# A change to a kernel

A Trainium2 kernel in raw Bass. Each change is traced through the code before it is run; then its result is given, and at the end why.

## The inputs

From the reference program:

~~~python
kernel_name = 'mk_xattn_ffn_d2_seqx_r8_a0d6be'
~~~

The reference program's inputs, by name, type and shape:

~~~text
x: float32 [32, 64, 256]
ctx_2048: float32 [32, 64, 256]
L0_xattn_W_q: float32 [64, 512]
L0_xattn_W_kv: float32 [64, 1024]
L0_xattn_W_out: float32 [512, 64]
L0_xattn_b_out: float32 [64]
L0_ffn_Wg: float32 [256, 8]
L0_ffn_W1: float32 [8, 256, 352]
L0_ffn_W3: float32 [8, 256, 352]
L0_ffn_W2: float32 [8, 352, 256]
L0_ffn_sw1: float32 [256, 352]
L0_ffn_sw3: float32 [256, 352]
L0_ffn_sw2: float32 [352, 256]
L1_xattn_wq: float32 [256, 2048]
L1_xattn_wk: float32 [256, 512]
L1_xattn_wv: float32 [256, 512]
L1_xattn_wo: float32 [2048, 256]
L1_xattn_wk_ctx: float32 [256, 512]
L1_xattn_wv_ctx: float32 [256, 512]
L1_xattn_q_norm_w: float32 [128]
L1_xattn_k_norm_w: float32 [128]
L1_ffn_gate_w: float32 [256, 8]
L1_ffn_w_gate: float32 [8, 256, 176]
L1_ffn_w_up: float32 [8, 256, 176]
L1_ffn_w_down: float32 [8, 176, 256]
~~~

## The kernel

This version passes the check below. Parts that the changes do not touch are left out, as marked.

~~~python
from contextlib import ExitStack
import numpy as np
# ... lines 3 to 8 stand in the diff
AX = mybir.AxisListType
P = 128
NB = 32
S = 64
D = 256
TILES = NB * S // P
LN_EPS = 1e-5
class Scope:
    def __init__(self, nc, ctx):
        self.nc, self.ctx = nc, ctx
    def sb(self, name, shape, dt=F32):
        return self.ctx.enter_context(self.nc.sbuf_tensor(name, shape, dt))
    def ps(self, name, shape, dt=F32):
        return self.ctx.enter_context(self.nc.psum_tensor(name, shape, dt))
    def sem(self, name):
        sem = self.ctx.enter_context(self.nc.semaphore(name))
        SPENT.append(sem)
        return sem
SPENT = []
def clear_spent(nc, live):
    with nc.Block() as block:
        @block.gpsimd
        def _(pool):
            for sem in SPENT:
                if not any(sem is other for other in live):
                    pool.sem_clear(sem)
    SPENT.clear()
def wait(eng, sem, value):
    if isinstance(value, int) and value <= 0:
        return
    eng.wait_ge(sem, value)
# ... lines 40 to 42 left out
    def exists(self, i, j):
        return not isinstance(i, int) or 0 <= self.body * i + j < self.steps
# ... lines 45 to 54 left out
        for j in range(self.body):
            step(turns - 1, j)
        for j in range(self.lag):
            step(turns + j // self.body, j % self.body)
H0 = 8
E0 = 64
def first_weights(nc, W_q, W_kv, W_out, b_out, x, x_all, x_loaded, ident, score_w, out_w, bias0):
    scale = float(E0) ** -0.5
    with ExitStack() as ctx:
        s = Scope(nc, ctx)
# ... lines 65 to 70 stand in the diff
        w_loaded = s.sem("w_loaded")
        zeroed = s.sem("zeroed")
        ident_ready = s.sem("ident_ready")
        turned = s.sem("turned")
        wT_ready = s.sem("wT_ready")
        products = s.sem("products")
        stored = s.sem("stored")
        with nc.Block() as block:
            @block.sync
            def _(sp):
                sp.dma_start(w_in[:, 0:512], W_q).then_inc(w_loaded, 16)
                sp.dma_start(w_in[:, 512:1536], W_kv).then_inc(w_loaded, 16)
                sp.dma_start(wo_in[:], W_out.rearrange("(p k) n -> k p n", k=P)).then_inc(w_loaded, 16)
                for b in range(2):
                    sp.dma_start(bias0[b * S:(b + 1) * S, :],
                                 b_out.rearrange("(d o) -> d o", o=1)).then_inc(w_loaded, 16)
                xt = x.rearrange("(t b) d n -> (b d) t n", b=2)
                for c in range(4):
                    sp.dma_start(x_all[:, 4 * c:4 * c + 4, :], xt[:, 4 * c:4 * c + 4, :]).then_inc(x_loaded, 16)
            @block.gpsimd
            def _(pool):
                nc.gpsimd.memset(ident[:], 0.0).then_inc(zeroed, 1)
# ... lines 93 to 99 stand in the diff
                pe.wait_ge(ident_ready, 1)
                for c in range(12):
                    last = nc.tensor.transpose(ps_t[:, c, :], w_in[:, c * P:(c + 1) * P], ident[0:E0, 0:E0])
                last.then_inc(turned, 1)
                pe.wait_ge(wT_ready, 1)
                for h in range(H0):
                    r, pair = E0 * (h % 2), h // 2
                    for b in range(2):
                        nc.tensor.matmul(ps_a[b * E0:(b + 1) * E0, h % 2, pair, :], wT[r:r + E0, pair, :],
                                         wT[r:r + E0, 4 + pair, :], start=True, stop=True)
                for h in range(H0):
                    r, pair = E0 * (h % 2), h // 2
                    last = nc.tensor.matmul(ps_b[r:r + E0, h % 2, pair, :], wT[r:r + E0, 8 + pair, :],
                                            wo_in[r:r + E0, pair, :], start=True, stop=True)
                last.then_inc(products, 1)
            @block.vector
            def _(dve):
# ... lines 117 to 128 stand in the diff
def rows_rstd_stage(nc, x_all, x_loaded, mean_var, rstd, label):
    with ExitStack() as ctx:
        s = Scope(nc, ctx)
        stats = s.sb(f"stats_{label}", [P, TILES, 6])
        std = s.sb(f"std_{label}", [P, TILES])
        stats_done = s.sem(f"stats_done_{label}")
        var_done = s.sem(f"var_done_{label}")
        eps_done = s.sem(f"eps_done_{label}")
        sqrt_done = s.sem(f"sqrt_done_{label}")
        rstd_done = s.sem(f"rstd_done_{label}")
# ... lines 139 to 146 left out
                    dve.wait_ge(stats_done, t + 1)
                    nc.vector.bn_aggr(mean_var[:, t, :], stats[:, t, :]).then_inc(var_done, 1)
                dve.wait_ge(var_done, TILES)
                nc.vector.tensor_scalar(std[:], mean_var[:, :, 1], LN_EPS, None, ALU.add).then_inc(eps_done, 1)
                dve.wait_ge(sqrt_done, 1)
                nc.vector.reciprocal(rstd[:], rstd[:]).then_inc(rstd_done, 1)
            @block.scalar
            def _(act):
                act.wait_ge(eps_done, 1)
                nc.scalar.activation(rstd[:], std[:], ACT.Sqrt).then_inc(sqrt_done, 1)
# ... lines 157 to 170 stand in the diff
        probs = s.sb("probs", [P, 4, 4, D])
        probs_T = room[:, 0:8, :].rearrange("p (u r k) n -> p u r k n", u=2, r=2)
# ... lines 173 to 184 stand in the diff
        scores_done = s.sem("scores_done")
        max_ready = s.sem("max_ready")
        exp_ready = s.sem("exp_ready")
        rden_ready = s.sem("rden_ready")
        probs_ready = s.sem("probs_ready")
        turned = s.sem("probs_turned")
        turned_a = s.sem("turned_copied_by_act")
        turned_d = s.sem("turned_copied_by_dve")
        pv_done = s.sem("pv_done")
        heads_ready = s.sem("heads_ready")
# ... lines 195 to 201 stand in the diff
            return 2 * i + j // UNITS
        with nc.Block() as block:
            @block.sync
            def _(sp):
# ... lines 206 to 213 stand in the diff
                with sp.Fori(1, TILES // 2) as i:
                    for k in range(2):
# ... lines 216 to 223 stand in the diff
                    nc.gpsimd.tensor_tensor(p3, p3, rden[:, j % 4, :].unsqueeze(2).to_broadcast([P, 4, D]),
                                            ALU.mult).then_inc(probs_ready, 1)
# ... lines 226 to 241 stand in the diff
                    pe.wait_ge(ctx_loaded[k], 48 * (i + (j // BODY0) + 1))
                    wait(pe, x_updated, 2 * (t - 1))
                    wait(pe, heads_ready, BODY0 * i + j - UNITS - 3)
                    for c in range(2):
                        last = nc.tensor.transpose(ps_o[:, 1, c * P:(c + 1) * P],
                                                   ctx_tile[:, k, c * P:(c + 1) * P], ident[:])
# ... lines 248 to 261 stand in the diff
                    pe.wait_ge(probs_ready, g + 1)
                    wait(pe, turned_a, g)
                    wait(pe, turned_d, g)
                    for r in range(2):
                        for kb in range(2):
                            for qb in range(2):
                                last = nc.tensor.transpose(ps_pT[:, r, kb, qb * P:(qb + 1) * P],
                                                           probs[:, j % 4, 2 * r + qb, kb * P:(kb + 1) * P], ident[:])
                    last.then_inc(turned, 1)
                def values(i, j):
                    g, k, b = BODY0 * i + j, j // UNITS % 2, j % 2
                    pe.wait_ge(turned_a, g + 1)
                    pe.wait_ge(turned_d, g + 1)
                    pe.wait_ge(ctxT_ready, tile_of(i, j) + 1)
                    wait(pe, heads_ready, g)
                    if (j - 1) % UNITS >= UNITS - 2:
                        wait(pe, x_updated, 2 * tile_of(i, j - 1) + (j - 1) % 2 + 1)
                    if j % UNITS == 2:
                        pe.wait_ge(ctxT_ready, turn.at_most(tile_of(i, j) + 2, TILES))
                    for kb in range(2):
                        for r in range(2):
                            last = nc.tensor.matmul(ps_o[r * E0:(r + 1) * E0, 0, :],
                                                    ctx_T[:, k, kb, b * E0:(b + 1) * E0],
# ... lines 285 to 287 left out
                def output(i, j):
                    t, b = tile_of(i, j), j % 2
                    pe.wait_ge(heads_ready, BODY0 * i + j + 1)
                    wait(pe, x_updated, 2 * t + b)
                    for pr in range(4):
                        last = nc.tensor.matmul(ps_o[b * E0:(b + 1) * E0, 1, :], out_w[:, pr, :],
                                                heads[:, b, pr, :], start=(pr == 0), stop=(pr == 3),
                                                skip_group_check=True)
                    last.then_inc(out_done, 1)
                def step(i, j):
                    if exists(i, j):
# ... lines 299 to 305 stand in the diff
                    if exists(i, j - 2):
                        turn_probs(i, j - 2)
                    if exists(i, j - 3):
# ... lines 309 to 315 stand in the diff
                def copy_context(i, j):
                    t = tile_of(i, j)
# ... lines 318 to 323 stand in the diff
                    wait(act, turned, g - 3)
                    for c in range(4):
                        last = nc.scalar.activation(probs[:, j % 4, c, :], ps_s[:, j % 2, c, :], ACT.Exp,
                                                    bias=neg_max[:, j % 4, c:c + 1], scale=1.0,
                                                    accum_out=den[:, j % 4, c:c + 1])
                    last.then_inc(exp_ready, 1)
                def copy_turned(i, j):
                    g = BODY0 * i + j
                    act.wait_ge(turned, g + 1)
                    wait(act, pv_done, g - 1)
                    nc.scalar.copy(probs_T[:, j % 2, 0], ps_pT[:, 0]).then_inc(turned_a, 1)
                def copy_heads(i, j):
                    t, b = tile_of(i, j), j % 2
                    act.wait_ge(pv_done, BODY0 * i + j + 1)
                    wait(act, out_done, 2 * (t - 1) + b + 1)
                    nc.scalar.copy(heads[:, b, j // 2 % 4, :], ps_o[:, 0, :]).then_inc(heads_ready, 1)
# ... lines 340 to 366 stand in the diff
                    wait(dve, exp_ready, g - 3)
                    nc.vector.tensor_reduce(neg_max[:, j % 4, :], ps_s[:, j % 2], AX.X, ALU.max,
                                            negate=True).then_inc(max_ready, 1)
                def copy_turned(i, j):
                    g = BODY0 * i + j
                    dve.wait_ge(turned, g + 1)
                    wait(dve, pv_done, g - 1)
                    nc.vector.tensor_copy(probs_T[:, j % 2, 1], ps_pT[:, 1]).then_inc(turned_d, 1)
                def denominators(i, j):
                    g = BODY0 * i + j
                    dve.wait_ge(exp_ready, g + 1)
                    wait(dve, probs_ready, g - 3)
                    nc.vector.reciprocal(rden[:, j % 4, :], den[:, j % 4, :]).then_inc(rden_ready, 1)
                def update(i, j):
                    t, b = tile_of(i, j), j % 2
                    r = slice(b * S, (b + 1) * S)
                    dve.wait_ge(out_done, 2 * t + b + 1)
                    nc.vector.scalar_tensor_tensor(x_all[r, t, :], ps_o[r, 1, :], bias0[r, 0:1], x_all[r, t, :],
                                                   ALU.add, ALU.add).then_inc(x_updated, 1)
# ... lines 386 to 403 stand in the diff
CHUNKS0 = [(0, 128), (128, 128), (256, 96)]
CAP = NB * S // E
SLOTS = E * CAP
FAR = 2 * SLOTS
def load_first_experts(eng, W1, W3, W2, w13, w2, loaded):
    for k in range(2):
        rows = slice(k * P, (k + 1) * P)
        for h, w in enumerate((W1, W3)):
            eng.dma_start(w13[:, k, :, h * HID0:(h + 1) * HID0],
# ... lines 413 to 423 left out
def logits_stage(nc, label, x_all, mean_var, rstd, ident, gate_w, gate_loaded, xn_all, logits):
    with ExitStack() as ctx:
        s = Scope(nc, ctx)
        rows = s.sb(f"rows_{label}", [P, 2, D])
        xT = s.sb(f"xT_{label}", [P, 2, D])
        ps_x = s.ps(f"ps_x_{label}", [P, 2, 512])
        ps_l = s.ps(f"ps_l_{label}", [P, 512])
# ... lines 431 to 437 left out
        exists = turn.exists
        with nc.Block() as block:
            @block.vector
            def _(dve):
                def step(i, j):
                    if exists(i, j):
                        t = 2 * i + j
                        wait(dve, turned, t - 1)
                        nc.vector.tensor_scalar(rows[:, j, :], x_all[:, t, :], mean_var[:, t, 0:1],
                                                column(rstd, t), ALU.subtract, ALU.mult).then_inc(rows_ready, 1)
# ... lines 448 to 473 left out
            def _(act):
                def step(i, j):
                    if exists(i, j):
# ... lines 477 to 479 left out
                        nc.scalar.copy(xT[:, j, :], ps_x[:, j, 0:D]).then_inc(xT_ready, 1)
# ... lines 481 to 485 left out
        self.eng, self.sem, self.n = eng, sem, 0
# ... lines 487 to 490 left out
def pick_first(link, nc, from_eight, values, best, ranked, rank, one_hot):
    wide = lambda a: a.unsqueeze(2).to_broadcast([P, TILES, E])
    per_expert = from_eight[:].unsqueeze(1).to_broadcast([P, TILES, E])
    link(nc.vector.tensor_reduce(best[:], values[:], AX.X, ALU.max))
    link(nc.vector.tensor_tensor(ranked[:], values[:], wide(best[:]), ALU.is_equal))
    link(nc.vector.tensor_tensor(ranked[:], ranked[:], per_expert, ALU.mult))
    link(nc.vector.tensor_reduce(rank[:], ranked[:], AX.X, ALU.min))
    link(nc.vector.tensor_tensor(one_hot[:], per_expert, wide(rank[:]), ALU.is_equal))
def first_routing(nc, logits, scatter_at, gather_at, gate):
    with ExitStack() as ctx:
        s = Scope(nc, ctx)
        BF = mybir.dt.bfloat16
        wide = lambda a: a.unsqueeze(2).to_broadcast([P, TILES, E])
# ... lines 504 to 518 left out
        ps_c = s.ps("r_ps_c", [P, 512])
# ... lines 520 to 526 left out
        with nc.Block() as block:
# ... lines 528 to 538 left out
            def _(dve):
# ... lines 540 to 543 left out
                nc.vector.tensor_tensor(shifted[:], logits[:], wide(best[:]), ALU.subtract).then_inc(shift_ready, 1)
# ... lines 545 to 548 left out
                link(nc.vector.tensor_tensor(ranked[:], one_hot[:], ps_c[:, 0:TILES * E].rearrange("p (t e) -> p t e", e=E),
                                             ALU.mult))
                link(nc.vector.tensor_reduce(pos[:], ranked[:], AX.X, ALU.add))
                link(nc.vector.tensor_scalar(keep[:], pos[:], float(CAP), None, ALU.is_le))
                link(nc.vector.tensor_tensor(gate[:], gate[:], keep[:], ALU.mult))
                link(nc.vector.tensor_scalar(slot[:], rank[:], float(CAP), float(E * CAP - 1), ALU.mult, ALU.add))
                link(nc.vector.tensor_tensor(slot[:], slot[:], pos[:], ALU.add))
                link(nc.vector.tensor_tensor(idx[:, 0, :], slot[:], far[:], ALU.subtract))
                link(nc.vector.tensor_tensor(idx[:, 0, :], idx[:, 0, :], keep[:], ALU.mult))
                link(nc.vector.tensor_tensor(idx[:, 0, :], idx[:, 0, :], far[:], ALU.add))
                link(nc.vector.tensor_scalar(idx[:, 1, :], slot[:], float(-(SLOTS - 1)), None, ALU.add))
                link(nc.vector.tensor_tensor(idx[:, 1, :], idx[:, 1, :], keep[:], ALU.mult))
# ... lines 561 to 577 left out
def first_ffn(nc, label, ident, weights, weights_loaded, x_all=None, xn_all=None, table=None, results=None, extra_pool=None):
    w13_of, w2_of = weights
    with ExitStack() as ctx:
        s = Scope(nc, ctx)
        rows = s.sb(f"rows_{label}", [P, 2, D])
        xT = s.sb(f"xT_{label}", [P, 2, D])
        hid = s.sb(f"hid_{label}", [P, 2, HID0])
        hT = s.sb(f"hT_{label}", [P, 2, 3, P])
        y = s.sb(f"y_{label}", [P, 2, D])
        ps_x = s.ps(f"ps_x_{label}", [P, 512])
        ps_h = s.ps(f"ps_h_{label}", [P, 2, 2, 512])
        ps_hT = s.ps(f"ps_hT_{label}", [P, 512])
        ps_y = s.ps(f"ps_y_{label}", [P, 512])
# ... lines 591 to 600 left out
        stored = [s.sem(f"stored{k}_{label}") for k in range(2)]
        each = 16 if table is not None else 1
        turn = Turns(2, TILES, 4, 2)
        exists = turn.exists
        with nc.Block() as block:
# ... lines 606 to 608 left out
            def _(sp):
                if table is None:
                    return
                def step(i, j):
# ... lines 613 to 616 left out
                    if exists(i, j - 3):
                        n = 2 * i + j - 3
                        sp.wait_ge(y_used, n + 1)
                        sp.dma_start(results[n], y[:, (j - 3) % 2, :]).then_inc(stored[(j - 3) % 2], 16)
# ... lines 621 to 625 left out
                for k in range(2):
                    sp.wait_ge(stored[k], 16 * TILES // 2)
            @block.tensor
            def _(pe):
# ... lines 630 to 653 left out
                def down(i, j):
# ... lines 655 to 657 left out
                    for c, (r0, w) in enumerate(CHUNKS0):
                        last = nc.tensor.matmul(ps_y[:, 0:D], hT[0:w, m, c, :], w2_of(i + j // 2, c)[0:w, :],
# ... lines 660 to 673 left out
            def _(act):
                def step(i, j):
                    if exists(i, j):
# ... lines 677 to 679 left out
                        nc.scalar.copy(xT[:, j, :], ps_x[:, 0:D]).then_inc(xT_ready, 1)
                    if exists(i, j - 2):
# ... lines 682 to 685 left out
                        nc.scalar.copy(hT[0:w, j, 2, :], ps_hT[0:w, 2 * P:3 * P])
                        nc.scalar.copy(hT[:, j, 0:2, :], ps_hT[:, 0:2 * P].rearrange("p (c n) -> p c n", c=2)).then_inc(hT_ready, 1)
# ... lines 688 to 695 left out
            def _(dve):
                def step(i, j):
# ... lines 698 to 701 left out
                    if exists(i, j - 1):
                        n, m = 2 * i + j - 1, (j - 1) % 2
                        dve.wait_ge(silu_ready, n + 1)
                        nc.vector.tensor_tensor(hid[:, m, :], hid[:, m, :], ps_h[:, m, 1, 0:HID0], ALU.mult).then_inc(hid_ready, 1)
                    if exists(i, j - 2):
                        n = 2 * i + j - 2
                        dve.wait_ge(y_done, n + 1)
                        if table is None:
                            nc.vector.tensor_tensor(x_all[:, n, :], x_all[:, n, :], ps_y[:, 0:D], ALU.add).then_inc(y_used, 1)
                        else:
                            wait(dve, stored[j], 16 * (i - 1))
                            nc.vector.tensor_copy(y[:, j, :], ps_y[:, 0:D]).then_inc(y_used, 1)
                turn.run(dve, step)
def first_experts(nc, x_all, mean_var, rstd, ident, Wg, shared_weights, w13, w2, loaded, table, results, table_zeroed,
                  prefetch):
    with ExitStack() as ctx:
        s = Scope(nc, ctx)
        xn_all = s.sb("xn_all_f", [P, TILES, D])
# ... lines 720 to 725 left out
        s2 = s.sb("s2", [P, 3, D])
# ... lines 727 to 750 left out
        with nc.Block() as block:
# ... lines 752 to 758 left out
            def _(dve):
                for t in range(TILES):
                    dve.wait_ge(gathered[t], 16)
                    nc.vector.scalar_tensor_tensor(x_all[:, t, :], xn_all[:, t, :], gate[:, t:t + 1], x_all[:, t, :],
                                                   ALU.mult, ALU.add).then_inc(added, 1)
H1 = 16
GROUPS = 4
DH = 128
HG = H1 // GROUPS
KEYS = 2 * S
# ... lines 769 to 780 left out
def rope_stage(nc, rope, q_norm, k_norm, tables, mask):
    with ExitStack() as ctx:
# ... lines 783 to 789 left out
        with nc.Block() as block:
            @block.sync
            def _(sp):
                for b in range(2):
                    sp.dma_start(angle[b * S:(b + 1) * S], rope.rearrange("c s d -> s c d")).then_inc(angle_loaded, 16)
                for n, v in enumerate((q_norm, k_norm)):
                    sp.dma_start(w[:, n, :], v.rearrange("(o d) -> o d", o=1).to_broadcast([P, DH])).then_inc(angle_loaded, 16)
            @block.vector
            def _(dve):
                dve.wait_ge(angle_loaded, 64)
                half = DH // 2
                link = Chain(dve, steps)
                link(nc.vector.tensor_scalar(w[:, 0, :], w[:, 0, :], float(DH) ** -0.5, None, ALU.mult))
                for n in range(2):
                    link(nc.vector.tensor_tensor(tables[:, n, 0, :], w[:, n, :], angle[:, 0, :], ALU.mult))
                    for a in range(2):
                        o = 1 - a
                        link(nc.vector.tensor_tensor(tables[:, n, 1, a * half:(a + 1) * half], w[:, n, o * half:(o + 1) * half],
                                                     angle[:, 1, a * half:(a + 1) * half], ALU.mult))
                link(nc.vector.tensor_copy(tables[0:S, 1, 0, :], w[0:S, 1, :]))
                link(nc.vector.memset(tables[0:S, 1, 1, :], 0.0))
            @block.gpsimd
            def _(pool):
                nc.gpsimd.memset(mask[:], 0.0).then_inc(zeros, 1)
                pool.wait_ge(zeros, 1)
                for h in range(2):
                    own = mask[h * S:(h + 1) * S, :, S:KEYS]
                    nc.gpsimd.affine_select(out=own, in_=own, compare_op=ALU.is_ge, fill=MASKED, base=0,
                                            pattern=[[0, 4], [-1, S]], channel_multiplier=1).then_inc(masked, 1)
def second_attention(nc, ctx_in, x_all, mean_var, rstd, ident, q_w, kv_w, o_w, loaded, tables, mask, prefetch):
    with ExitStack() as ctx:
# ... lines 821 to 824 left out
        rows = s.sb("a_rows", [P, 2, 2, D])
# ... lines 826 to 834 left out
        qT = s.sb("a_qT", [P, 2, GROUPS, 2, HG, S])
# ... lines 836 to 840 left out
        heads = s.sb("a_heads", [P, 2, HG, 2, S])
        ps_p = [s.ps(f"a_ps_p{n}", [P, 512]) for n in range(2)]
        ps_r = s.ps("a_ps_r", [P, 512])
        ps_s = s.ps("a_ps_s", [P, 4, KEYS])
        ps_pT = s.ps("a_ps_pT", [P, 4, P])
        ps_o = s.ps("a_ps_o", [P, 2, HG, S])
        ps_y = s.ps("a_ps_y", [P, 512])
        ps_x = s.ps("a_ps_x", [P, 512])
        ident_cast = s.sem("ident_cast")
        ctx_loaded = [s.sem(f"a_ctx_loaded{k}") for k in range(2)]
        xn_ready = s.sem("a_xn_ready")
# ... lines 852 to 864 left out
        scores_done = s.sem("a_scores_done")
# ... lines 866 to 876 left out
        exists = turn.exists
        src_tile = ctx_in.rearrange("(t b) d n -> (b d) t n", b=2)
# ... lines 879 to 882 left out
        with nc.Block() as block:
            @block.sync
            def _(sp):
                for k in range(2):
                    sp.dma_start(rows[:, k, 1, :], src_tile[:, k, :]).then_inc(ctx_loaded[k], 16)
                prefetch(sp)
                with sp.Fori(1, TILES // 2) as i:
                    for k in range(2):
                        sp.wait_ge(rows_turned, 2 * i + k - 1)
                        sp.dma_start(rows[:, k, 1, :], src_tile[:, 2 * i + k, :]).then_inc(ctx_loaded[k], 16)
            @block.gpsimd
            def _(pool):
                nc.gpsimd.memset(eps[:], RMS_EPS)
                nc.gpsimd.tensor_copy(ident_b[:], ident[:]).then_inc(ident_cast, 1)
                def rope(i, j, n):
# ... lines 898 to 902 left out
                    nc.gpsimd.tensor_tensor(turned_cos[:, n], turned_cos[:, n],
                                            inv_rms[:, 2 * (j % 2) + n, :].unsqueeze(2).to_broadcast([P, HG, DH]),
                                            ALU.mult).then_inc(roped[n], 1)
                def normalise(i, j):
                    u, m = BODY1 * i + j, j % 2
                    pool.wait_ge(rden_ready, u + 1)
                    nc.gpsimd.tensor_tensor(probs[:, m], probs[:, m], rden[:, m, :].unsqueeze(2).to_broadcast([P, 4, KEYS]),
                                            ALU.mult).then_inc(probs_ready, 1)
# ... lines 911 to 919 left out
            def _(pe):
                def turn_rows(i, j):
                    t, k = 2 * i + j // GROUPS, j // GROUPS % 2
                    pe.wait_ge(xn_ready, t + 1)
                    pe.wait_ge(ctx_loaded[k], 16 * (i + j // BODY1 + 1))
# ... lines 925 to 930 left out
                def project(i, j, n):
# ... lines 932 to 937 left out
                    if j % GROUPS < 2:
                        kind = 2 * (j % GROUPS)
                        for part in range(2):
                            for c in range(2):
                                last = nc.tensor.matmul(ps_p[n][part * S:(part + 1) * S, :],
                                                        rowsT[:, k, 1 - part, c, n * S:(n + 1) * S],
                                                        kv_w[:, kind + part, c, :], start=(c == 0), stop=(c == 1),
# ... lines 945 to 958 left out
                def score(i, j):
# ... lines 960 to 963 left out
                    nc.tensor.matmul(ps_s[:].rearrange("p a b -> p (a b)"), ident_b[:], mask[:].rearrange("p a b -> p (a b)"),
                                     start=True, stop=False)
                    for b in range(2):
                        for m in range(2):
                            last = nc.tensor.matmul(ps_s[:, 2 * b + m, :],
                                                    qT[:, k, g, b, 2 * m:2 * m + 2, :].rearrange("p h s -> p (h s)"),
                                                    kT[:, k, b, g, :], start=False, stop=(b == 1 and m == 1))
                    last.then_inc(scores_done, 1)
# ... lines 972 to 989 left out
                def output(i, j):
# ... lines 991 to 994 left out
                    for h in range(HG):
                        last = nc.tensor.matmul(ps_y[:, 0:D], heads[:, j % 2, h].rearrange("p b s -> p (b s)"),
# ... lines 997 to 1023 left out
            def _(act):
                def copy_rows(i, j):
# ... lines 1026 to 1028 left out
                    nc.scalar.copy(rowsT[:, k].rearrange("p a c n -> p (a c n)"), ps_x[:]).then_inc(rowsT_ready, 1)
                def keep_values(i, j, n):
# ... lines 1031 to 1033 left out
                    nc.scalar.copy(v[:, k, n, :], ps_p[n][:]).then_inc(v_kept[n], 1)
# ... lines 1035 to 1039 left out
                def inverse(i, j, n):
                    r, c = rope_steps(i, j), 2 * (j % 2) + n
                    act.wait_ge(summed[n], r + 1)
                    nc.scalar.activation(log_sq[:, c, :], mean_sq[:, c, :], ACT.Ln, bias=eps[:, 0:1],
                                         scale=1.0 / DH).then_inc(log_done, 1)
                    act.wait_ge(log_done, 2 * r + n + 1)
                    wait(act, roped[n], r - 1)
                    nc.scalar.activation(inv_rms[:, c, :], log_sq[:, c, :], ACT.Exp, scale=-0.5).then_inc(inv_ready[n], 1)
                def keep_rope(i, j, n):
                    k, r = j // GROUPS % 2, rope_steps(i, j)
                    act.wait_ge(rope_turned[n], r + 1)
                    if j % GROUPS == 0:
                        nc.scalar.copy(kT[:, k, n].rearrange("p g n -> p (g n)"), ps_r[:]).then_inc(rope_kept[n], 1)
                    else:
                        g = 2 * (j % GROUPS - 2) + n
                        nc.scalar.copy(qT[:, k, g].rearrange("p b h s -> p h b s"),
                                       ps_r[:].rearrange("p (h b s) -> p h b s", h=HG, b=2)).then_inc(rope_kept[n], 1)
                def exponents(i, j):
# ... lines 1058 to 1060 left out
                    for a in range(4):
                        last = nc.scalar.activation(probs[:, m, a, :], ps_s[:, a, :], ACT.Exp, bias=neg_max[:, m, a:a + 1],
                                                    scale=1.0, accum_out=den[:, m, a:a + 1])
                    last.then_inc(exp_ready, 1)
                def keep_heads(i, j):
# ... lines 1066 to 1068 left out
                    nc.scalar.copy(heads[:, m].rearrange("p h b s -> p b h s"), ps_o[:]).then_inc(heads_ready, 1)
# ... lines 1070 to 1098 left out
            def _(dve):
                def normalise_rows(i, j):
                    t, k = 2 * i + j // GROUPS, j // GROUPS % 2
                    wait(dve, rows_turned, t - 1)
                    nc.vector.tensor_scalar(rows[:, k, 0, :], x_all[:, t, :], mean_var[:, t, 0:1], column(rstd, t),
                                            ALU.subtract, ALU.mult).then_inc(xn_ready, 1)
                def rotate(i, j, n):
                    r, c = rope_steps(i, j), 2 * (j % 2) + n
                    q_or_k = 1 if j % GROUPS == 0 else 0
                    half = DH // 2
# ... lines 1109 to 1113 left out
                    def table(which, lo, hi):
                        return tables[:, q_or_k, which, lo:hi].unsqueeze(1).to_broadcast([P, HG, hi - lo])
                    nc.vector.tensor_tensor(turned_cos[:, n], job, table(0, 0, DH), ALU.mult)
                    nc.vector.tensor_tensor(turned_sin[:, n, :, 0:half], job[:, :, half:DH], table(1, 0, half), ALU.mult)
                    nc.vector.tensor_tensor(turned_sin[:, n, :, half:DH], job[:, :, 0:half], table(1, half, DH),
                                            ALU.mult).then_inc(rotated[n], 1)
                def maxima(i, j):
                    u, m = BODY1 * i + j, j % 2
                    dve.wait_ge(scores_done, u + 1)
                    wait(dve, exp_ready, u - 1)
                    nc.vector.tensor_reduce(neg_max[:, m, :], ps_s[:], AX.X, ALU.max, negate=True).then_inc(max_ready, 1)
# ... lines 1125 to 1134 left out
                def update(i, j):
                    t = 2 * i + j // GROUPS
                    dve.wait_ge(out_done, BODY1 * i + j + 1)
                    nc.vector.tensor_tensor(x_all[:, t, :], x_all[:, t, :], ps_y[:, 0:D], ALU.add).then_inc(x_updated, 1)
# ... lines 1139 to 1167 left out
def second_routing(nc, logits, combine):
    with ExitStack() as ctx:
# ... lines 1170 to 1183 left out
        wide = lambda a: a.unsqueeze(2).to_broadcast([P, TILES, E])
        with nc.Block() as block:
# ... lines 1186 to 1190 left out
            def _(dve):
# ... lines 1192 to 1194 left out
                link(nc.vector.tensor_scalar(ranked[:], hot[0][:], -3e38, None, ALU.mult))
                link(nc.vector.tensor_tensor(rest[:], logits[:], ranked[:], ALU.add))
                pick_first(link, nc, from_eight, rest, best[1], ranked, rank, hot[1])
                nc.vector.tensor_tensor(ratio[:], best[1][:], best[0][:], ALU.subtract).then_inc(diff_ready, 1)
# ... lines 1199 to 1201 left out
                link(nc.vector.tensor_tensor(weight[1][:], weight[0][:], ratio[:], ALU.mult))
                link(nc.vector.tensor_tensor(hot[0][:], hot[0][:], wide(weight[0][:]), ALU.mult))
                link(nc.vector.tensor_tensor(hot[1][:], hot[1][:], wide(weight[1][:]), ALU.mult))
# ... lines 1205 to 1209 left out
def second_ffn(nc, x_all, xn_all, ident, w_gu, w_d, loaded, combine, out):
    with ExitStack() as ctx:
        s = Scope(nc, ctx)
        rows = s.sb("e_rows", [P, 2, D])
# ... lines 1214 to 1217 left out
        ps_h = [s.ps(f"e_ps_h{n}", [P, 512]) for n in range(4)]
        ps_t = [s.ps(f"e_ps_t{n}", [P, 4, P]) for n in range(2)]
        ps_x = s.ps("e_ps_x", [P, 512])
        ps_y = s.ps("e_ps_y", [P, 512])
# ... lines 1222 to 1231 left out
        stored = s.sem("e_stored")
        turn = Turns(BODY2, TILES * E, E + 3)
        exists = turn.exists
# ... lines 1235 to 1237 left out
        def tile_of(i, j):
            return 2 * i + j // E
        def groups_due(j):
            return [(n, j - at) for n, at in enumerate(turn_at) if (j - at) % E == 0]
        with nc.Block() as block:
            @block.sync
            def _(sp):
                for t in range(TILES):
                    sp.wait_ge(x_ready, t + 1)
                    sp.dma_start(out_tile[:, t, :], x_all[:, t, :]).then_inc(stored, 16)
                sp.wait_ge(stored, 16 * TILES)
            @block.tensor
            def _(pe):
                def turn_rows(i, j):
                    t, k = tile_of(i, j), j // E % 2
# ... lines 1253 to 1257 left out
                def hidden(i, j):
                    u, k = BODY2 * i + j, j // E
                    pe.wait_ge(xT_ready, tile_of(i, j) + 1)
# ... lines 1261 to 1265 left out
                def turn_group(i, j, n):
                    t, k = tile_of(i, j), j // E % 2
# ... lines 1268 to 1275 left out
                def down(i, j):
                    t, k = tile_of(i, j), j // E % 2
                    pe.wait_ge(hT_ready, 3 * t + 3)
                    wait(pe, x_ready, t)
                    for m in range(BLOCKS1):
                        last = nc.tensor.matmul(ps_y[:, 0:D], hT[:, k, m, :], w_d[:, m, :],
# ... lines 1282 to 1297 left out
            def _(act):
                def copy_rows(i, j):
                    t, k = tile_of(i, j), j // E % 2
                    act.wait_ge(rows_turned, t + 1)
                    wait(act, h_done, E * (t - 1))
                    nc.scalar.copy(xT[:, k].rearrange("p c n -> p (c n)"), ps_x[:, 0:D]).then_inc(xT_ready, 1)
# ... lines 1304 to 1308 left out
                def copy_group(i, j, n):
                    t, k = tile_of(i, j), j // E % 2
# ... lines 1311 to 1313 left out
                    nc.scalar.copy(hT[:, k, lo:hi, :], ps_t[(3 * (j // E) + n) % 2][:, 0:hi - lo, :]).then_inc(hT_ready, 1)
# ... lines 1315 to 1325 left out
            def _(dve):
                def stage_rows(i, j):
                    t = tile_of(i, j)
                    wait(dve, rows_turned, t - 1)
                    nc.vector.tensor_copy(rows[:, j // E % 2, :], xn_all[:, t, :]).then_inc(rows_ready, 1)
                def gated(i, j):
                    u, t, k, e = BODY2 * i + j, tile_of(i, j), j // E, j % E
# ... lines 1333 to 1336 left out
                    nc.vector.scalar_tensor_tensor(hid[:, k, e * HID1:(e + 1) * HID1], act_g[:, j % 4, :], w,
                                                   ps_h[j % 4][:, HID1:2 * HID1], ALU.mult, ALU.mult).then_inc(hid_ready, 1)
                def update(i, j):
                    t = tile_of(i, j)
                    dve.wait_ge(y_done, t + 1)
                    nc.vector.tensor_tensor(x_all[:, t, :], x_all[:, t, :], ps_y[:, 0:D], ALU.add).then_inc(x_ready, 1)
# ... lines 1343 to 1351 left out
def second_experts(nc, x_all, mean_var, rstd, ident, gate_w_in, w_gu, w_d, loaded, out):
    with ExitStack() as ctx:
        s = Scope(nc, ctx)
        xn_all = s.sb("xn_all_e", [P, TILES, D])
# ... lines 1356 to 1366 left out
def build(nc, a, out):
    SPENT.clear()
    table = nc.dram_tensor("expert_rows", [SLOTS, D], F32, kind="Internal").ap()
    results = nc.dram_tensor("expert_results", [SLOTS, D], F32, kind="Internal").ap()
    with ExitStack() as ctx:
        s = Scope(nc, ctx)
        x_all = s.sb("x_all", [P, TILES, D])
# ... lines 1374 to 1376 left out
        q_w = s.sb("q_w", [P, 2, H1 * DH])
        kv_w = s.sb("kv_w", [P, 4, 2, GROUPS * DH])
        o_w = s.sb("o_w", [P, H1, D])
        x_loaded = s.sem("x_loaded")
        second_loaded = s.sem("second_attention_loaded")
        with ExitStack() as first:
            f = Scope(nc, first)
            w13 = f.sb("w13", [P, 2, E, 2 * HID0])
            w2 = f.sb("w2", [P, 3, E, D])
            first_loaded = f.sem("first_experts_loaded")
# ... lines 1387 to 1393 stand in the diff
                zero_made = t.sem("zero_made")
                with nc.Block() as block:
                    @block.gpsimd
                    def _(pool):
                        nc.gpsimd.memset(zero[:], 0.0).then_inc(zero_made, 1)
                first_weights(nc, a["L0_xattn_W_q"], a["L0_xattn_W_kv"], a["L0_xattn_W_out"], a["L0_xattn_b_out"],
                              a["x"], x_all, x_loaded, ident, score_w, out_w, bias0)
                rows_rstd_stage(nc, x_all, x_loaded, mean_var, rstd, "a")
                def prefetch_experts(sp):
                    load_first_experts(sp, a["L0_ffn_W1"], a["L0_ffn_W3"], a["L0_ffn_W2"], w13, w2, first_loaded)
# ... lines 1404 to 1409 left out
                first_attention(nc, a["ctx_2048"], x_all, mean_var, rstd, ident, score_w, out_w, bias0, o_w,
# ... lines 1411 to 1418 left out
        w_d = s.sb("w_d", [P, BLOCKS1, D])
# ... lines 1420 to 1431 left out
def rope_angles():
    half = np.arange(0, DH, 2, dtype=np.float64) / DH
    angle = np.outer(np.arange(S, dtype=np.float64), 1.0 / 10000.0 ** half)
    cos, sin = np.cos(angle), np.sin(angle)
    return np.stack([np.concatenate([cos, cos], -1), np.concatenate([-sin, sin], -1)]).astype(np.float32)
def kernel(**inputs):
# ... lines 1438 to 1444 left out
    out = nc.dram_tensor("out", (NB, S, D), F32, kind="ExternalOutput").ap()
# ... lines 1446 to 1448 left out
~~~

## The check

Each version is built for the chip and then run in the instruction-level simulator with its race detector on. The run must end, and the outputs must be finite and agree with the reference within bounds. A version can fail by a data race, a semaphore race, a deadlock, NaN or inf, wrong values, a read of memory that it has not written, or a refusal by the build. The simulator fills memory that was never written with NaN and refuses most reads of bytes that still belong to an earlier tile.

## Change 1, to the kernel above

~~~diff
--- before.py
+++ after.py
@@ -3,6 +3,7 @@
 import concourse.bass as bass
 from concourse import mybir
 F32 = mybir.dt.float32
+F32R = mybir.dt.float32r
 I32 = mybir.dt.int32
 ALU = mybir.AluOpType
 ACT = mybir.ActivationFunctionType
@@ -65,6 +66,7 @@
         w_in = s.sb("w_in", [E0, 3 * H0 * E0])
         wo_in = s.sb("wo_in", [P, H0 // 2, E0])
         wT = s.sb("wT", [P, 12, E0])
+        a_w = s.sb("a_w", [P, H0 // 2, P])
         ps_t = s.ps("ps_t", [P, 16, E0])
         ps_a = s.ps("ps_a", [P, 2, 8, E0])
         ps_b = s.ps("ps_b", [P, 2, 8, E0])
@@ -93,7 +95,6 @@
                 pool.wait_ge(zeroed, 1)
                 nc.gpsimd.affine_select(out=ident[:], in_=ident[:], compare_op=ALU.not_equal, fill=1.0,
                                         base=0, pattern=[[-1, P]], channel_multiplier=1).then_inc(ident_ready, 1)
-                nc.gpsimd.memset(score_w[:], 0.0).then_inc(zeroed, 1)
             @block.tensor
             def _(pe):
                 pe.wait_ge(w_loaded, 80)
@@ -117,12 +118,13 @@
                 dve.wait_ge(turned, 1)
                 nc.vector.tensor_copy(wT[:], ps_t[:, 0:12, :]).then_inc(wT_ready, 1)
                 dve.wait_ge(products, 1)
-                dve.wait_ge(zeroed, 2)
-                for b in range(2):
-                    r = slice(b * E0, (b + 1) * E0)
-                    for odd in range(2):
-                        nc.vector.tensor_scalar(score_w[r, odd::2, r], ps_a[r, odd, 0:4, :], scale, None,
-                                                ALU.mult).then_inc(stored, 1)
+                for odd in range(2):
+                    nc.vector.tensor_scalar(a_w[:, :, odd * E0:(odd + 1) * E0], ps_a[:, odd, 0:4, :], scale, None,
+                                            ALU.mult).then_inc(stored, 1)
+                dve.wait_ge(stored, 2)
+                nc.vector.tensor_copy(score_w[:, :, 0, :], a_w[:]).then_inc(stored, 1)
+                dve.wait_ge(stored, 3)
+                nc.vector.tensor_tensor(score_w[:, :, 1, :], a_w[:], score_w[:, :, 0, :], ALU.subtract).then_inc(stored, 1)
                 for odd in range(2):
                     r = slice(odd * E0, (odd + 1) * E0)
                     nc.vector.tensor_copy(out_w[r, :, :], ps_b[r, odd, 0:4, :]).then_inc(stored, 1)
@@ -157,14 +159,17 @@
 UNITS = H0 // 2 * 2
 BODY0 = 2 * UNITS
 STEPS0 = TILES * UNITS
+CTX_AT = 4
 def first_attention(nc, ctx_in, x_all, mean_var, rstd, ident, score_w, out_w, bias0, room, prefetch):
     with ExitStack() as ctx:
         s = Scope(nc, ctx)
         ctx_tile = s.sb("ctx_tile", [P, 2, D])
-        ctx_pad = s.sb("ctx_pad", [P, 2, 2, D])
+        ctx_twice = s.sb("ctx_twice", [P, 2, 2, D])
+        ctx_split = s.sb("ctx_split", [P, 2, 2, 2, D], F32R)
         ctx_T = s.sb("ctx_T", [P, 2, 2, P])
         xn = s.sb("xn", [P, 2, D])
-        q_sb = s.sb("q_sb", [P, 2, 2, D])
+        x_split = s.sb("x_split", [P, 2, 2, D], F32R)
+        q_split = s.sb("q_split", [P, 2, 2, D], F32R)
         neg_max = s.sb("neg_max", [P, 4, 4])
         den = s.sb("den", [P, 4, 4])
         rden = s.sb("rden", [P, 4, 4])
@@ -173,12 +178,17 @@
         heads = room[:, 8:16, :].rearrange("p (b q) n -> p b q n", b=2)
         ps_s = s.ps("ps_s", [P, 2, 4, D])
         ps_pT = s.ps("ps_pT", [P, 2, 2, D])
-        ps_q = s.ps("ps_q", [P, 2, D])
+        ps_q = s.ps("ps_q", [P, D])
         ps_o = s.ps("ps_o", [P, 2, D])
         ctx_loaded = [s.sem(f"ctx_loaded{k}") for k in range(2)]
-        pads_zero = s.sem("pads_zero")
+        ctx_high = s.sem("ctx_high")
+        ctx_parted = s.sem("ctx_parted")
         xn_ready = s.sem("xn_ready")
+        x_high = s.sem("x_high")
+        x_parted = s.sem("x_parted")
         q_done = s.sem("q_done")
+        q_high_a = s.sem("q_high_by_act")
+        q_high_d = s.sem("q_high_by_dve")
         q_ready = s.sem("q_ready")
         ctxT_done = s.sem("ctxT_done")
         ctxT_ready = s.sem("ctxT_ready")
@@ -195,7 +205,7 @@
         out_done = s.sem("out_done")
         x_updated = s.sem("x_updated")
         src_tile = ctx_in.rearrange("(t b) d n -> (b d) t n", b=2)
-        src_batch = ctx_in.rearrange("(t b) d n -> b d t n", b=2)
+        src_batch = ctx_in.rearrange("(t b) d n -> d t b n", b=2)
         turn = Turns(BODY0, STEPS0, 4)
         exists = turn.exists
         def tile_of(i, j):
@@ -206,8 +216,8 @@
                 def load(t, k, i):
                     wait(sp, scores_done, UNITS * (t - 1))
                     sp.dma_start(ctx_tile[:, k, :], src_tile[:, t, :]).then_inc(ctx_loaded[k], 16)
-                    for b in range(2):
-                        sp.dma_start(ctx_pad[b * S:(b + 1) * S, k, b, :], src_batch[b, :, t, :]).then_inc(ctx_loaded[k], 16)
+                    for half in range(2):
+                        sp.dma_start(ctx_twice[half * S:(half + 1) * S, k], src_batch[:, t]).then_inc(ctx_loaded[k], 16)
                 for k in range(2):
                     load(k, k, 0)
                 prefetch(sp)
@@ -216,8 +226,15 @@
                         load(2 * i + k, k, i)
             @block.gpsimd
             def _(pool):
-                for b in range(2):
-                    nc.gpsimd.memset(ctx_pad[(1 - b) * S:(2 - b) * S, :, b, :], 0.0).then_inc(pads_zero, 1)
+                def part_context(i, j, b):
+                    t, k = tile_of(i, j), j // UNITS % 2
+                    pool.wait_ge(ctx_loaded[k], 48 * (i + j // BODY0 + 1))
+                    wait(pool, scores_done, UNITS * (t - 1))
+                    nc.gpsimd.tensor_tensor(ctx_split[:, k, b, 0, :], ctx_twice[:, k, b, :], ctx_twice[:, k, b, :],
+                                            ALU.max).then_inc(ctx_high, 1)
+                    pool.wait_ge(ctx_high, 2 * t + b + 1)
+                    nc.gpsimd.tensor_tensor(ctx_split[:, k, b, 1, :], ctx_twice[:, k, b, :], ctx_split[:, k, b, 0, :],
+                                            ALU.subtract).then_inc(ctx_parted, 1)
                 def normalise(i, j):
                     pool.wait_ge(rden_ready, BODY0 * i + j + 1)
                     p3 = probs[:, j % 4]
@@ -226,16 +243,21 @@
                 def step(i, j):
                     if exists(i, j):
                         normalise(i, j)
+                    b = j % UNITS - CTX_AT
+                    if b in (0, 1) and exists(i, j - b + UNITS - CTX_AT):
+                        part_context(i, j - b + UNITS - CTX_AT, b)
+                for b in range(2):
+                    part_context(0, 0, b)
                 turn.run(pool, step)
             @block.tensor
             def _(pe):
                 def project(i, j):
-                    t, pair = tile_of(i, j), BODY0 // 2 * i + j // 2
-                    pe.wait_ge(xn_ready, t + 1)
-                    wait(pe, q_ready, pair)
-                    for r in range(2):
-                        last = nc.tensor.matmul(ps_q[:, r, :], score_w[:, (j + r) % H0, :], xn[:, j // UNITS % 2, :],
-                                                start=True, stop=True)
+                    t, g, k, b = tile_of(i, j), BODY0 * i + j, j // UNITS % 2, j % 2
+                    pe.wait_ge(x_parted, 2 * t + b + 1)
+                    wait(pe, q_ready, 2 * g)
+                    for part in range(2):
+                        last = nc.tensor.matmul(ps_q[:], score_w[:, j // 2 % 4, part, :], x_split[:, k, b, :],
+                                                start=(part == 0), stop=(part == 1))
                     last.then_inc(q_done, 1)
                 def turn_context(i, j):
                     t, k = tile_of(i, j), j // UNITS % 2
@@ -248,14 +270,15 @@
                     last.then_inc(ctxT_done, 1)
                 def score(i, j):
                     g, k, b = BODY0 * i + j, j // UNITS, j % 2
-                    pe.wait_ge(q_ready, BODY0 // 2 * i + j // 2 + 1)
-                    pe.wait_ge(ctx_loaded[k], 48 * (i + 1))
+                    pe.wait_ge(q_ready, 2 * (g + 1))
+                    pe.wait_ge(ctx_parted, 2 * tile_of(i, j) + b + 1)
                     wait(pe, exp_ready, g - 1)
                     for r in range(2):
                         for qb in range(2):
-                            last = nc.tensor.matmul(ps_s[:, j % 2, 2 * r + qb, :],
-                                                    q_sb[:, j // 2 % 2, r, qb * P:(qb + 1) * P],
-                                                    ctx_pad[:, k, b, :], start=True, stop=True)
+                            for part in range(2):
+                                last = nc.tensor.matmul(ps_s[:, j % 2, 2 * r + qb, :],
+                                                        q_split[:, j % 2, r, qb * P:(qb + 1) * P],
+                                                        ctx_split[:, k, b, part, :], start=(part == 0), stop=(part == 1))
                     last.then_inc(scores_done, 1)
                 def turn_probs(i, j):
                     g = BODY0 * i + j
@@ -299,7 +322,7 @@
                         score(i, j)
                     if j % UNITS == 5 and exists(i, j + UNITS):
                         turn_context(i, j + UNITS)
-                    if j % 2 == 1 and exists(i, j + 1):
+                    if exists(i, j + 1):
                         project(i, j + 1)
                     if (j - 4) % UNITS >= UNITS - 2 and exists(i, j - 4):
                         output(i, j - 4)
@@ -309,7 +332,6 @@
                         values(i, j - 3)
                 turn_context(0, 0)
                 project(0, 0)
-                pe.wait_ge(pads_zero, 2)
                 turn.run(pe, step)
             @block.scalar
             def _(act):
@@ -318,6 +340,18 @@
                     act.wait_ge(ctxT_done, t + 1)
                     wait(act, pv_done, UNITS * (t - 1))
                     nc.scalar.copy(ctx_T[:, j // UNITS % 2].rearrange("p k c -> p (k c)"), ps_o[:, 1, :]).then_inc(ctxT_ready, 1)
+                def keep_x_high(i, j):
+                    t, k = tile_of(i, j), j // UNITS % 2
+                    act.wait_ge(xn_ready, t + 1)
+                    wait(act, q_done, UNITS * (t - 1))
+                    for b in range(2):
+                        r = slice(b * S, (b + 1) * S)
+                        nc.scalar.copy(x_split[r, k, b, :], xn[r, k, :]).then_inc(x_high, 1)
+                def keep_q_high(i, j):
+                    g = BODY0 * i + j
+                    act.wait_ge(q_done, g + 1)
+                    wait(act, scores_done, g - 1)
+                    nc.scalar.copy(q_split[0:E0, j % 2, 0, :], ps_q[0:E0, :]).then_inc(q_high_a, 1)
                 def exponents(i, j):
                     g = BODY0 * i + j
                     act.wait_ge(max_ready, g + 1)
@@ -340,27 +374,46 @@
                 def step(i, j):
                     if j % UNITS == 5 and exists(i, j + UNITS):
                         copy_context(i, j + UNITS)
+                    if j % UNITS == 2 and exists(i, j + UNITS):
+                        keep_x_high(i, j + UNITS)
+                    if exists(i, j + 1):
+                        keep_q_high(i, j + 1)
                     if exists(i, j):
                         exponents(i, j)
                     if exists(i, j - 2):
                         copy_turned(i, j - 2)
                     if exists(i, j - 3):
                         copy_heads(i, j - 3)
+                keep_x_high(0, 0)
                 copy_context(0, 0)
+                keep_q_high(0, 0)
                 turn.run(act, step)
             @block.vector
             def _(dve):
                 def normalise_rows(i, j):
                     t = tile_of(i, j)
-                    wait(dve, q_done, 4 * (t - 1))
+                    wait(dve, x_parted, 2 * (t - 1))
                     nc.vector.tensor_scalar(xn[:, j // UNITS % 2, :], x_all[:, t, :], mean_var[:, t, 0:1],
                                             rstd[:, t:t + 1] if isinstance(t, int) else rstd[:, bass.ds(t, 1)],
                                             ALU.subtract, ALU.mult).then_inc(xn_ready, 1)
-                def copy_q(i, j):
-                    pair = BODY0 // 2 * i + j // 2
-                    dve.wait_ge(q_done, pair + 1)
-                    wait(dve, scores_done, 2 * (pair - 1))
-                    nc.vector.tensor_copy(q_sb[:, j // 2 % 2], ps_q[:]).then_inc(q_ready, 1)
+                def part_rows(i, j):
+                    t, k = tile_of(i, j), j // UNITS % 2
+                    dve.wait_ge(x_high, 2 * t + 2)
+                    wait(dve, q_done, UNITS * (t - 1))
+                    for b in range(2):
+                        own, other = slice(b * S, (b + 1) * S), slice((1 - b) * S, (2 - b) * S)
+                        nc.vector.tensor_tensor(x_split[other, k, b, :], xn[own, k, :], x_split[own, k, b, :],
+                                                ALU.subtract).then_inc(x_parted, 1)
+                def part_q(i, j):
+                    g = BODY0 * i + j
+                    dve.wait_ge(q_high_a, g + 1)
+                    wait(dve, scores_done, g - 1)
+                    nc.vector.tensor_copy(q_split[E0:P, j % 2, 1, :], ps_q[E0:P, :]).then_inc(q_high_d, 1)
+                    nc.vector.tensor_tensor(q_split[E0:P, j % 2, 0, :], ps_q[0:E0, :], q_split[0:E0, j % 2, 0, :],
+                                            ALU.subtract).then_inc(q_ready, 1)
+                    dve.wait_ge(q_high_d, g + 1)
+                    nc.vector.tensor_tensor(q_split[0:E0, j % 2, 1, :], ps_q[E0:P, :], q_split[E0:P, j % 2, 1, :],
+                                            ALU.subtract).then_inc(q_ready, 1)
                 def maxima(i, j):
                     g = BODY0 * i + j
                     dve.wait_ge(scores_done, g + 1)
@@ -386,18 +439,21 @@
                 def step(i, j):
                     if exists(i, j):
                         maxima(i, j)
-                    if j % 2 == 1 and exists(i, j + 1):
-                        copy_q(i, j + 1)
+                    if exists(i, j + 1):
+                        part_q(i, j + 1)
                     if (j - 4) % UNITS >= UNITS - 2 and exists(i, j - 4):
                         update(i, j - 4)
-                    if j % UNITS == 3 and exists(i, j + UNITS):
+                    if j % UNITS == 0 and exists(i, j + UNITS):
                         normalise_rows(i, j + UNITS)
+                    if j % UNITS == 4 and exists(i, j + UNITS):
+                        part_rows(i, j + UNITS)
                     if exists(i, j - 2):
                         copy_turned(i, j - 2)
                     if exists(i, j):
                         denominators(i, j)
                 normalise_rows(0, 0)
-                copy_q(0, 0)
+                part_rows(0, 0)
+                part_q(0, 0)
                 turn.run(dve, step)
 E = 8
 HID0 = 352
@@ -1387,7 +1443,7 @@
             table_zeroed = f.sem("table_zeroed")
             with ExitStack() as attention:
                 t = Scope(nc, attention)
-                score_w = t.sb("score_w", [P, H0, P])
+                score_w = t.sb("score_w", [P, H0 // 2, 2, P], F32R)
                 out_w = t.sb("out_w", [P, H0 // 2, E0])
                 bias0 = t.sb("bias0", [P, 1])
                 zero = t.sb("zero", [P, D])
~~~

### Trace

1. Hunks in order.
- The F32R alias and `a_w` [P,4,P] are added.
- The `score_w` memset and the wait on `zeroed` 2 go. The `score_w` fill becomes scaled copies into `a_w`, then a high part and a low part.
- `ctx_pad` becomes `ctx_twice` and `ctx_split`. `x_split` is new, and `q_sb` becomes `q_split`.
- `ps_q` shrinks from [P,2,D] to [P,D]. `pads_zero` goes and six semaphores arrive.
- The context DMA writes both batches into each partition half. Pool gains `part_context`.
- `project` runs once per unit, and `score` accumulates two parts.
- ACT gains `keep_x_high` and `keep_q_high`. DVE gains `part_rows` and `part_q`, and `normalise_rows` moves to j%8 == 0.
- `score_w` becomes [P,4,2,P] F32R.

2. Algebra of q. `ps_a` holds the same product in both 64-row halves, so `a_w[:, pair]` has A twice down the rows, with odd and even heads side by side in its 128 columns. For b=0, `x_split` rows 0:64 are high and 64:128 low; for b=1 the halves swap. Contracting 128 rows gives A_part·(high+low), and the two parts sum to A·x. `ps_q[0:64]` is head 2·pair and `ps_q[64:128]` is head 2·pair+1.

3. Algebra of scores. For r=0, `q_split` rows 0:64 are the high part of `ps_q[0:64]` and rows 64:128 are its residue. For r=1, rows 64:128 are high and rows 0:64 the residue of `ps_q[64:128]`. `ctx_split` has the context in both halves, so both parts sum to q·ctx. Each group runs start at part 0 and stop at part 1 with no other group between. Values agree.

4. Is all of `score_w` written without the memset? The `a_w` writes cover columns 0:64 and 64:128 of all 128 rows. `dve.wait_ge(stored, 2)` then orders the copy to part 0, and `stored` 3 orders the subtract to part 1. Later `stored` increments come from the same queue after those waits, so 2 and 3 are unambiguous. The whole tensor is written.

5. DMA: `src_batch[:, t]` is [64,2,256], equal to `ctx_twice[half, k]`. Three DMAs give 48 per load, matching `48 * (i + j // BODY0 + 1)`. A reload for t waits for `scores_done` 8(t-1), which means tile t-2 is fully scored. Those scores waited for `ctx_parted`, so Pool's reads had ended.

6. Pool indices. At j=4, b=0, the job is j'=8; at j=5, b=1, again 8. At 12 and 13 it is 16: tile 2i+2, k=0, count 48(i+2), the third load for i=1. The initial loop does tile 0. `ctx_high` reaches 2t+b+1 exactly after this op, as Pool runs b=0 then b=1. Slot reuse waits on `scores_done` 8(t-1). In the final turn j=12 is refused by `exists`, and drain steps 0 to 3 give negative b. Each lane is read back by the core that wrote it, with a wait as well.

7. `xn` and `x_split`. `normalise_rows` for t waits on `x_parted` 2(t-1), so tile t-2's residues are done, which themselves waited for `x_high`; both readers of `xn` are finished. `keep_x_high` waits for `q_done` 8(t-1), releasing the slot from tile t-2. `part_rows` waits for `x_high` 2t+2, then writes the opposite half. `project` waits for 2t+b+1. For t=0: 1, then 2; for t=15: 31, then 32, the total. Both SBUF inputs of the subtract start at the same partition, so the Trainium skill's quadrant hang on VectorE does not apply.

8. `ps_q` and `q_split`. For g=0, `project` has no `q_ready` to wait for, ACT waits for `q_done` 1, DVE waits for `q_high_a` 1 and gives two `q_ready` increments. For g=1, `project` waits for `q_ready` 2, so DVE's reads of `ps_q` are over, and ACT's by way of `q_high_a`. At g=5 the wait is 10. At g=127 it is 254. The reader of the DVE copy waits for `q_high_d` g+1. Overwriting slot g%2 waits for `scores_done` g-1, so unit g-2 is scored. No bank access overlaps within `ps_q`.

9. Could the new order deadlock? Start: DVE normalises, ACT keeps x high, DVE parts, PE projects, ACT keeps q high, DVE parts q, PE scores once Pool has parted the context. ACT's `copy_context` between needs only PE's first transposes. In steady step j: PE scores j and projects j+1; ACT keeps q high before exponents; DVE does maxima then `part_q`. Neither needs a later instruction of the other. At tile edges, xn at j=0, x high at j=2 and residues at j=4 precede project 8, issued at j=7. Pool's parts at 4 and 5 precede score 8. No cycle appears.

10. PSUM size: `ps_s` takes 8 KiB, `ps_pT` 4 KiB, `ps_q` now 1 KiB, `ps_o` 2 KiB. Could `ps_q` and `ps_o[:, 0]` land in one bank? If the tensors were packed by bytes, `ps_q` would occupy 12 to 13 KiB and `ps_o[:, 0]` 13 to 14 KiB, both in bank 6. Then `values` for j-3 could write while ACT or DVE reads `ps_q`, and the Trainium skill's PSUM page calls that a collision within a bank and quadrant. If each PSUM tensor starts on a bank, `ps_q` is alone as before. Every other PSUM tensor printed fills whole banks, some with unused columns, so the passing code does not settle it. The printed lines contain no allocator rule either, so this is the open risk.

11. Operands: both operands of each changed matmul are F32R, and every F32R byte is written by a compute op with F32R output. N is 256, inside a bank. GpSimd touches only SBUF. The split keeps high and low, so precision loss stays small. The Trainium skill does not give the rounding of F32R writes.

12. SBUF in attention: growth is `ctx_split` 8 KiB plus `x_split` 4 KiB. The large visible tensors come to 184,320 bytes. Left-out declarations would have to exceed 28 KiB to pass 208 KiB, which looks unlikely.

13. Weighing: values, counts, slot reuse and order all close. The riskiest new access is the pair of engines reading `ps_q`; the chain `q_high_a` to `q_ready` 2g closes it. The remaining doubt is the half-bank `ps_q`, which would show as a bank conflict only under byte packing. The forecast is a narrow pass.

Verdict before the run: it passes the check (chance of passing: 57 in 100).

### Result

The version was refused by the build.

~~~text
AssertionError: tensor_tensor on nc.gpsimd: max with in0 dt.float32, in1 dt.float32 and out dt.float32r has no Pool-engine datapath: with a floating-point out the Pool engine runs only pow, or add, subtract and mult on floating-point inputs (neuron-cc: NCC_IBIR766 "the Pool engine only supports pow/add/subtract/mult for float TensorTensor", or NCC_IXCG966 / NCC_IXCG083 when in0 is a 32- or 64-bit integer); use nc.vector.tensor_tensor
  line 1466, in build: first_attention(nc, a["ctx_2048"], x_all, mean_var, rstd, ident, score_w, out_w, bias0, o_w,
  line 227, in first_attention: @block.gpsimd
  line 250, in _: part_context(0, 0, b)
  line 233, in part_context: nc.gpsimd.tensor_tensor(ctx_split[:, k, b, 0, :], ctx_twice[:, k, b, :], ctx_twice[:, k, b, :],
~~~

## Trying a fix

The build refuses a `tensor_tensor` on `nc.gpsimd` with `max`, both inputs float32 and the output float32r. Lines 250, 232 to 233 and 1466 are the message's own numbers for the calls and lead to the first operation of `part_context`, the changed line that forms the high part of the context: `ctx_twice` is compared with itself only so that the value is rounded on its way into `ctx_split`. The message lists what the Pool engine runs for a floating-point output: pow, add, subtract and mult. `ALU.max` is outside that list, whatever the data; step 11 checked memory and dtypes, not the operation. The repair tried here writes the same value through a listed operation. Multiplying by a written 1.0 keeps the job on Pool, beside its subtract, and leaves `ctx_high` and every count alone. No other printed Pool `tensor_tensor` uses an unlisted operation.

~~~diff
--- before.py
+++ after.py
@@ -167,4 +167,5 @@
         ctx_twice = s.sb("ctx_twice", [P, 2, 2, D])
         ctx_split = s.sb("ctx_split", [P, 2, 2, 2, D], F32R)
+        ctx_one = s.sb("ctx_one", [P, 1])
         ctx_T = s.sb("ctx_T", [P, 2, 2, P])
         xn = s.sb("xn", [P, 2, D])
@@ -182,4 +183,5 @@
         ps_o = s.ps("ps_o", [P, 2, D])
         ctx_loaded = [s.sem(f"ctx_loaded{k}") for k in range(2)]
+        ctx_one_ready = s.sem("ctx_one_ready")
         ctx_high = s.sem("ctx_high")
         ctx_parted = s.sem("ctx_parted")
@@ -227,10 +229,12 @@
             @block.gpsimd
             def _(pool):
+                nc.gpsimd.memset(ctx_one[:], 1.0).then_inc(ctx_one_ready, 1)
+                pool.wait_ge(ctx_one_ready, 1)
                 def part_context(i, j, b):
                     t, k = tile_of(i, j), j // UNITS % 2
                     pool.wait_ge(ctx_loaded[k], 48 * (i + j // BODY0 + 1))
                     wait(pool, scores_done, UNITS * (t - 1))
-                    nc.gpsimd.tensor_tensor(ctx_split[:, k, b, 0, :], ctx_twice[:, k, b, :], ctx_twice[:, k, b, :],
-                                            ALU.max).then_inc(ctx_high, 1)
+                    nc.gpsimd.tensor_tensor(ctx_split[:, k, b, 0, :], ctx_twice[:, k, b, :],
+                                            ctx_one[:].to_broadcast([P, D]), ALU.mult).then_inc(ctx_high, 1)
                     pool.wait_ge(ctx_high, 2 * t + b + 1)
                     nc.gpsimd.tensor_tensor(ctx_split[:, k, b, 1, :], ctx_twice[:, k, b, :], ctx_split[:, k, b, 0, :],
~~~

`mult` on float32 inputs is in the message's list, and a product with 1.0 is the value itself before rounding, so the high part and its residue keep their meaning. The memset is waited for once, and no old count moves. New needs are one float per partition and one semaphore. The build stopped early, so later float32r operands and the half-bank `ps_q` remain untried; a second hidden fault is the main risk. Chance of passing: 70 in 100.

The patched version passed the check.

The run confirms that the patched version builds and passes the check; it was not run on a chip. The patch cures the fault and keeps the split, the Pool placement and the old waits. It costs a one-column tile, a semaphore, and one Pool memset with a wait before the first part. The memset and its wait were not tested apart from the multiply. One number is wrong: the message has "line 233, in part_context"; 232 is not in it.

## Why change 1 failed

The deciding rule comes from the message: with a floating-point output, the Pool engine's `tensor_tensor` runs a fixed set of operations, and the assertion fires as the instruction is created, before any data or wait matters. Before the change the context reached `ctx_pad` by DMA and was used as float32, so no rounding copy was needed on Pool, and the printed Pool `tensor_tensor` calls used `ALU.mult`.

On a chip. The build refuses this version, so no program exists and nothing reaches a chip.

The trace in hindsight. Step 11 went wrong. It closed operand legality with "GpSimd touches only SBUF" and "every F32R byte is written by a compute op with F32R output", and never asked whether the engine runs the operation. Step 6 followed `part_context` for its indices, counts, slot reuse and the cores' lanes, not for its operation. The printed Pool `tensor_tensor` calls in the unchanged lines use `ALU.mult`; that contrast marked `ALU.max` as new to the engine.

Steps 10 and 13 left the bank placement of the 1 KiB `ps_q` as the open risk, and step 13 weighed the version without the operation in `part_context`. The patched version keeps `ps_q` as `[P, D]` and passes, so the check found no conflict there.

Step 9 says `project` 8 is issued at j=7; that agrees with `if exists(i, j + 1)`. The counts in steps 5 to 8 also agree with the code, and the patched version leaves those waits in place.

To carry over. When a change adds a `tensor_tensor` on `nc.gpsimd` with a floating-point output, check the ALU operation itself against add, subtract, mult and pow, besides its memory, dtypes and waits.
